# A change to a kernel

A Trainium2 kernel in raw Bass. Each change is traced through the code before it is run; then its result is given, and at the end why.

## The inputs

From the reference program:

~~~python
kernel_name = 'mk_recurrent_d1_jaxref_r8_4da4af'
~~~

The reference program's inputs, by name, type and shape:

~~~text
L0_attn_x: float32 [8, 512, 128]
L0_attn_Wkqv: float32 [4, 128, 384]
L0_attn_Wm1: float32 [4, 128, 256]
L0_attn_bm1: float32 [4, 256]
L0_attn_Wm2: float32 [4, 128, 128]
L0_attn_bm2: float32 [4, 128]
L0_attn_gn_g: float32 [4, 128]
L0_attn_gn_b: float32 [4, 128]
L0_attn_Wf1: float32 [4, 128, 256]
L0_attn_bf1: float32 [4, 256]
L0_attn_Wf2: float32 [4, 256, 128]
L0_attn_bf2: float32 [4, 128]
L0_attn_ln_g: float32 [4, 128]
L0_attn_ln_b: float32 [4, 128]
L0_ffn_gate_w: float32 [128, 8]
L0_ffn_w1: float32 [8, 128, 512]
L0_ffn_b1: float32 [8, 512]
L0_ffn_w2: float32 [8, 512, 128]
L0_ffn_b2: float32 [8, 128]
~~~

## The kernel

This version passes the check below. Parts that the changes do not touch are left out, as marked.

~~~python
import concourse.bass as bass
from concourse import mybir
from contextlib import ExitStack
def retention_moe_kernel(nc, x, Wkqv, Wm1, bm1, Wm2, bm2, gn_g, gn_b, Wf1, bf1, Wf2, bf2, ln_g, ln_b,
                         gate_w, w1, b1, w2, b2, row_floor, out):
    f32 = mybir.dt.float32
    i32 = mybir.dt.int32
    u32 = mybir.dt.uint32
    ALU = mybir.AluOpType
    ACT = mybir.ActivationFunctionType
    AX = mybir.AxisListType.X
    B, S, D = x.shape
    L = Wkqv.shape[0]
    E, FF = w1.shape[0], w1.shape[2]
    P = 128
    C = S // P
    KF = FF // P
    NT = B * C
    TOK = B * S
    SLOT_TILES = (TOK + E * (P - 1)) // P
    H1 = D + 1
    ROW = D + 2
    EPS = 1e-5
    TILE_LAG = 3
    TURN_TILES = SLOT_TILES // (L - 1)
    TILES = SLOT_TILES + TILE_LAG
    assert D == P and SLOT_TILES % (L - 1) == 0 and KF == C and B == 2 * L and TURN_TILES == 13
    x_slots = nc.dram_tensor("x_slots", [TILES * P, ROW], f32, kind="Internal").ap()
    y_rows = nc.dram_tensor("y_rows", [TOK + TILES * P, D], f32, kind="Internal").ap()
    ctx = ExitStack()
    with ctx:
        def sb(name, shape, dt=f32):
            return ctx.enter_context(nc.sbuf_tensor(name, shape, dt))
        def sem(name):
            return ctx.enter_context(nc.semaphore(name))
        pair = ctx.enter_context(nc.psum_tensor("pair", [P, 2, 512], f32))
        bank = {k: ctx.enter_context(nc.psum_tensor(f"bank{k}", [P, 512], f32)) for k in range(2, 8)}
        x_sb = sb("x_sb", [P, NT, D])
        xn = sb("xn", [P, NT, ROW])
# ... lines 40 to 48 left out
        all_f1 = sb("all_f1", [P, L, 2 * D])
# ... lines 50 to 52 left out
        NPAR = 9
        GATE_B, VAL_B, W2_B, GN_G, GN_B, F_B, LN_G, LN_B = 0, 1, 2, 3, 4, 5, 7, 8
        all_par = sb("all_par", [P, L, NPAR])
# ... lines 56 to 63 left out
        ident = sb("ident", [P, P])
        causal = sb("causal", [P, P])
        before = sb("before", [P, P])
        ones = sb("ones", [P, 2 * P])
        mean_of = sb("mean_of", [P, P])
        half_neg = sb("half_neg", [P, C])
# ... lines 70 to 83 left out
        zhat = sb("zhat", [P, 2, C, D])
# ... lines 85 to 87 left out
        rs3 = sb("rs3", [P, C])
        ln_st = sb("ln_st", [P, 2, C, 6])
        ln_mv = sb("ln_mv", [P, 2, C, 2])
        ln_ve = sb("ln_ve", [P, 2, C])
        ln_rs = sb("ln_rs", [P, 2, C])
        ln_nb = sb("ln_nb", [P, 2, C])
        gs_st = sb("gs_st", [P, 6])
        gs_mv = sb("gs_mv", [P, 2])
        gs = sb("gs", [P, 2])
        gn_m = sb("gn_m", [P, 2])
        gn_nv = sb("gn_nv", [P, 1])
        gn_ve = sb("gn_ve", [P, 1])
        gn_rs = sb("gn_rs", [P, 1])
# ... lines 101 to 103 left out
        NROWS = 10 * L
        R_BM1, R_BM2, R_GG, R_GB, R_BF1, R_BF2, R_LG, R_LB = (L * k for k in (0, 2, 3, 4, 5, 7, 8, 9))
        rows = sb("rows", [NROWS, P])
        rowsT = sb("rowsT", [P, NROWS])
        wkqv_sb = moe_b1[:, 0:3, :].rearrange("p e f -> p (e f)").rearrange("p (l f) -> p l f", l=L)
        wm1_sb = moe_b1[:, 3:5, :].rearrange("p e f -> p (e f)").rearrange("p (l f) -> p l f", l=L)
        wT_sb = [moe_b1[:, 5 + i, 0:3 * D] for i in range(2)]
        fill = moe_b1[:, 7, 0:H1]
        fill_id = sb("fill_id", [P, TILES], i32)
        TE = NT * E
# ... lines 114 to 150 left out
        w2_in, f1_in, f2_in, ln_in = sem("w2_in"), sem("f1_in"), sem("f2_in"), sem("ln_in")
        experts_in, bias1_in = sem("experts_in"), sem("bias1_in")
        const_made = sem("const_made")
        fill_made, filled_out = sem("fill_made"), sem("filled_out")
        col_made, ids_made = sem("col_made"), sem("ids_made")
        ln_chain, ln_var, ln_rstd = sem("ln_chain"), sem("ln_var"), sem("ln_rstd")
        ln_shift = sem("ln_shift")
        xn_done, pe_xT, xT_done, pe_gate = sem("xn_done"), sem("pe_xT"), sem("xT_done"), sem("pe_gate")
        pe_wT, wT_done, pe_prod, prod_done = sem("pe_wT"), sem("wT_done"), sem("pe_prod"), sem("prod_done")
        pe_rows, rows_done, pe_fb, par_done = sem("pe_rows"), sem("rows_done"), sem("pe_fb"), sem("par_done")
        r_step, r_exp, pe_prefix, route_done = sem("r_step"), sem("r_exp"), sem("pe_prefix"), sem("route_done")
        r_shift = sem("r_shift")
        scattered = sem("scattered")
        m_set, w_set, w2_set = sem("m_set"), sem("w_set"), sem("w2_set")
        f1_set, f2_set, ln_set = sem("f1_set"), sem("f2_set"), sem("ln_set")
        pe_S, pe_q, pe_A, pe_u, pe_uT = sem("pe_S"), sem("pe_q"), sem("pe_A"), sem("pe_u"), sem("pe_uT")
# ... lines 167 to 174 left out
        z_done, hg_done, htok_done, hT_done = sem("z_done"), sem("hg_done"), sem("htok_done"), sem("hT_done")
# ... lines 176 to 185 left out
        def need(eng, s, v):
            if not isinstance(v, int) or v > 0:
                eng.wait_ge(s, v)
        def alone(eng, s, v):
            eng.wait_ge(s, v)
            if not isinstance(v, int):
                eng.sem_inc(passed, 1)
        def steps(eng, step, turns, width, lag):
            for t in range(width):
                step(0, t)
            with eng.Fori(1, turns) as l:
                for t in range(width):
                    step(l, t)
            for t in range(lag):
                step(turns, t)
        def at(l, t, late, width, count):
            b, l = (t - late) % width, l + (t - late) // width
            if isinstance(l, int) and (l < 0 or l * width + b >= count):
                return None
            return l * width + b, b, l
        LB = L * B
        LAG = 3
        EARLY, LATE, LATER, LAST = range(4)
        TURNS = [[LATE] if t in (0, 3, 5) else [EARLY, LATE] for t in range(B)]
        assert sum(map(len, TURNS)) == TURN_TILES
        def turn(l, t, place):
            if isinstance(l, int) and (l == 0 or l >= L):
                if l == 0 and t == B - 1 and place != EARLY:
                    j = place - LATE
                    return j, TURN_TILES - TILE_LAG + j
                return None
            if place not in TURNS[t]:
                return None
            k = sum(map(len, TURNS[:t])) + TURNS[t].index(place)
            return (l - 1) * TURN_TILES + TILE_LAG + k, k
        def turns_before(l, t, place):
            if isinstance(l, int) and l == 0:
                return max(0, place - LATE) if t == B - 1 else 0
            if isinstance(l, int) and l >= L:
                return TILES
            k = sum(map(len, TURNS[:t])) + sum(p < place for p in TURNS[t])
            return (l - 1) * TURN_TILES + TILE_LAG + k
        def expert(eng, loaded, j, k, behind):
            if behind == TILE_LAG and k >= 2:
                return loaded[k - 2]
            e = eng.value_load(tile_e[0:1, bass.ds(j - behind, 1)], min_val=0, max_val=E - 1)
            if behind == 1:
                loaded[k] = e
            return e
        def first_turns(j):
            return isinstance(j, int) and j < TILE_LAG
        def buffer_of(k):
            return k % 4 if k < 12 else 4
        def used_before(l, k):
            return (l - 1) * (3 if k < 12 else 1) + (k // 4 if k < 12 else 0)
        @block.sync
        def _(sp):
            def load_x(b):
                sp.dma_start(x_sb[:, b * C:(b + 1) * C, :],
                             x[b].rearrange("(c p) d -> p c d", p=P)).then_inc(x_in[b], 16)
# ... lines 246 to 279 left out
            def load_tile(j, k):
                if not isinstance(j, int):
                    alone(sp, pe_xt, j - TILE_LAG + 1)
                q = buffer_of(k)
                sp.dma_start(xt[q][:, :], x_slots[bass.ds(j * P, P), :]).then_inc(xt_in[q], 16)
# ... lines 285 to 298 left out
            for b in range(B):
                sp.wait_ge(e_o, b + 1)
                sp.dma_start(out[b].rearrange("(c p) d -> p c d", p=P),
                             x_sb[:, b * C:(b + 1) * C, :]).then_inc(out_done, 16)
            sp.wait_ge(out_done, 16 * B)
        @block.gpsimd
        def _(pool):
            pool.memset(ones[:, :], 1.0).then_inc(const_made, 1)
            pool.memset(half_neg[:, :], -0.5).then_inc(const_made, 1)
            pool.memset(mean_of[:, :], 1.0 / D).then_inc(const_made, 1)
            pool.wait_ge(const_made, 1)
# ... lines 310 to 316 left out
            pool.iota(fill_id[:, :], pattern=[[P, TILES]], base=TOK, channel_multiplier=1)\
                .then_inc(fill_made, 1)
            pool.memset(xn[:, :, D:H1], 1.0).then_inc(col_made, 1)
            pool.memset(htok[:, :, D:H1], 1.0).then_inc(col_made, 1)
            pool.iota(xn[:, :, H1:ROW].rearrange("p t w -> p (t w)").bitcast(i32), pattern=[[P, NT]],
                      base=0, channel_multiplier=1).then_inc(ids_made, 1)
            pool.iota(iota_e[:, :], pattern=[[1, E]], base=-E, channel_multiplier=0,
                      allow_small_or_imprecise_dtypes=True).then_inc(ids_made, 1)
            pool.iota(tile_at[:, :], pattern=[[1, TILES]], base=0, channel_multiplier=0,
                      allow_small_or_imprecise_dtypes=True).then_inc(ids_made, 1)
            pool.iota(filled[:, :], pattern=[[P, NT]], base=0, channel_multiplier=0,
                      allow_small_or_imprecise_dtypes=True).then_inc(ids_made, 1)
            def ln_pow(k, b):
                pool.wait_ge(ln_var, k + 1)
                pool.tensor_tensor(ln_rs[:, b % 2, :], ln_ve[:, b % 2, :], half_neg[:, :], ALU.pow)\
                    .then_inc(ln_rstd, 1)
            pool.wait_ge(const_made, 6)
            for b in range(B):
                ln_pow(b, b)
            def set_m(l):
                need(pool, pe_q, (l + 1) * B)
                pool.tensor_copy(m_l[:, :], next_m[:, l, :]).then_inc(m_set, 1)
            def set_w(l):
                need(pool, pe_a, l * B)
                need(pool, th_done, l * B)
                need(pool, gg_done, l * B)
                need(pool, act_done, l * B)
                pool.tensor_copy(par[:, GATE_B:VAL_B + 1], all_par[:, l, GATE_B:VAL_B + 1])
                pool.tensor_copy(w_l[:, :], all_w[:, l, :]).then_inc(w_set, 1)
            def set_w2(l):
                need(pool, pe_w2, l * B)
                need(pool, gn_affine, l * B)
                pool.tensor_copy(w2_l[:, :], all_w2[:, l, :])
                pool.tensor_copy(par[:, W2_B:GN_B + 1], all_par[:, l, W2_B:GN_B + 1]).then_inc(w2_set, 1)
            def set_f1(l):
                need(pool, G_done, l * B * 2)
                pool.tensor_copy(par[:, F_B:F_B + 2], all_par[:, l, F_B:F_B + 2])
                pool.tensor_copy(f1_l[:, :], all_f1[:, l, :]).then_inc(f1_set, 1)
            def set_f2(l):
                need(pool, pe_z, l * B)
                pool.tensor_copy(f2_l[:, :, :], all_f2[:, l, :, :]).then_inc(f2_set, 1)
            def set_ln(l):
                need(pool, hT_done, l * B)
                need(pool, htok_done, l * B)
                pool.tensor_copy(par[:, LN_G:LN_B + 1], all_par[:, l, LN_G:LN_B + 1])
                pool.tensor_copy(lg_l[:, :], all_lg[:, l, :])
                pool.tensor_copy(lb_l[:, :], all_lb[:, l, :]).then_inc(ln_set, 1)
            pool.wait_ge(prod_done, L)
            pool.wait_ge(par_done, 1)
            pool.wait_ge(w2_in, 16)
            pool.wait_ge(f1_in, 16)
            pool.wait_ge(f2_in, 16)
            pool.wait_ge(ln_in, 32)
            def scatter(first, last):
                for k in range(first, last):
                    pool.indirect_dma_start(x_slots[:, :], bass.IndirectOffsetOnAxis(ap=pos[:, k:k + 1], axis=0),
                                            xn[:, k, :], None).then_inc(scattered, 16)
            def step(l, t):
                first = isinstance(l, int) and l == 0
# ... lines 376 to 378 left out
                if w := at(l, t, 3, B, LB):
                    n, b, _ = w
                    if b == 0:
                        pool.wait_ge(ln_set, w[2] + 1)
                    pool.wait_ge(z_done, n + 1)
                    pool.tensor_tensor(hg[:, :, :], zhat[:, b % 2, :, :],
                                       lg_l[:, :].unsqueeze(1).broadcast_to([P, C, D]), ALU.mult)\
# ... lines 386 to 397 left out
                    {0: set_w, 1: set_f1, 2: set_ln, B - 1: set_m}[t](l)
                tile_rows(l, t, LATE)
                if w := at(l, t, 1, B, LB):
                    pool.wait_ge(gn_var, w[0] + 1)
                    pool.tensor_tensor(gn_rs[:, :], gn_ve[:, :], half_neg[:, 0:1], ALU.pow).then_inc(gn_rstd, 1)
                if w := at(l, t, 2, B, LB):
                    ln_pow(w[0] + B, w[1])
                if w := at(l, t, 1, B, LB):
                    n, b, _ = w
                    pool.wait_ge(gn_done, n + 1)
                    pool.tensor_tensor(y_sb[:, :], gn_sb[:, :], hT[:, b, :], ALU.add).then_inc(y_done, 1)
            def tile_rows(l, t, place):
                w = turn(l, t, place)
                if w is None or first_turns(w[0]):
                    return
                j, k = w
                q = buffer_of(k)
                pool.wait_ge(yt_out[q], 16 * (1 + used_before(l, k)))
                pool.tensor_copy(tile_ids[q][:, :], slot_ids[:, bass.ds(j - TILE_LAG, 1)]).then_inc(ids_set, 1)
                alone(pool, ids_set, j - TILE_LAG + 1)
                alone(pool, yt_done, j - TILE_LAG + 1)
                pool.indirect_dma_start(y_rows[:, :], bass.IndirectOffsetOnAxis(ap=tile_ids[q][:, :], axis=0),
                                        yt[q][:, :], None).then_inc(yt_out[q], 16)
            pool.tensor_copy(m_l[:, :], next_m[:, L - 1, :]).then_inc(m_set, 1)
            for t in range(B):
# ... lines 423 to 427 left out
            for q in range(5):
                pool.indirect_dma_start(y_rows[:, :], bass.IndirectOffsetOnAxis(ap=tile_ids[q][:, :], axis=0),
                                        yt[q][:, :], None).then_inc(yt_out[q], 16)
            pool.wait_ge(ids_in, 16)
            with pool.Fori(1, L) as l:
# ... lines 433 to 438 left out
            for b in range(B):
                of_b = slice(b * C, (b + 1) * C)
                pool.tensor_tensor(sw[:, of_b, 0:D], htok[:, of_b, 0:D],
                                   half_w[:, of_b].unsqueeze(2).broadcast_to([P, C, D]), ALU.mult).then_inc(e_sw, 1)
            for b in range(B):
                pool.wait_ge(e_s, b + 1)
                pool.tensor_tensor(x_sb[:, b * C:(b + 1) * C, :], x_sb[:, b * C:(b + 1) * C, :],
                                   u_sb[:, :, :] if b % 2 else A_sb[:, :, :], ALU.add).then_inc(e_o, 1)
        @block.scalar
        def _(act):
            act.dma_start(wkqv_sb, Wkqv.rearrange("l p f -> p l f")).then_inc(kqv_in, 16)
            def ln_apply(k, b, dst, src, done):
                act.wait_ge(ln_shift, k + 1)
                for c in range(C):
                    last = act.activation(dst(c), src(c), ACT.Identity, bias=ln_nb[:, b % 2, c:c + 1],
                                          scale=ln_rs[:, b % 2, c:c + 1])
                last.then_inc(done, 1)
            for b in range(B + 1):
                if b < B:
                    ln_apply(b, b, lambda c: xn[:, b * C + c, 0:D], lambda c: x_sb[:, b * C + c, :], xn_done)
                if b < L:
                    act.wait_ge(pe_wT, b + 1)
                    need(act, pe_prod, b - 1)
                    act.activation(wT_sb[b % 2], bank[2 + b % 2][:, 0:3 * D], ACT.Copy).then_inc(wT_done, 1)
                if b:
                    act.wait_ge(pe_xT, b)
                    act.activation(hT[:, b - 1, :], pair[:, (b - 1) % 2, :], ACT.Copy).then_inc(xT_done, 1)
            def tile_in(l, t, place):
                w = turn(l, t, place)
                if w is not None and not (isinstance(w[0], int) and w[0] < 2):
                    act.wait_ge(pe_hT, w[0] - 1)
                    act.activation(h_T[:, :], bank[4][:, :], ACT.Copy).then_inc(hT_copied, 1)
            def tile_gelu(w):
                if w is not None and not (isinstance(w[0], int) and w[0] < 1):
                    act.wait_ge(hb_done, w[0])
                    act.activation(h_act[:, :], h_in[:, :], ACT.Gelu).then_inc(h_done, 1)
            def last_turn(l, t):
                if isinstance(l, int) and (l == 0 or t > 0):
                    return None
                return turn(l, t - 1, LATE) if t else ((l - 1) * TURN_TILES + TILE_LAG - 1, TURN_TILES - 1)
            def step(l, t):
                first = isinstance(l, int) and l == 0
                if w := at(l, t, 0, B, LB):
                    act.wait_ge(pe_q, w[0] + 1)
                    act.activation(q_sb[:, :], pair[:, 0, :], ACT.Copy).then_inc(q_done, 1)
                    if isinstance(l, int) and l == 0 and t == 0:
                        act.wait_ge(r_shift, 1)
                        act.activation(r_a[:, :, :], r_c[:, :, :], ACT.Exp).then_inc(r_exp, 1)
                tile_gelu(last_turn(l, t))
                if w := at(l, t, 3, B, LB):
                    n, b, _ = w
                    need(act, hg_done, n - 1)
                    ln_apply(n + B, b, lambda c: zhat[:, b % 2, c, :], lambda c: bank[7][:, c * D:(c + 1) * D], z_done)
                if w := at(l, t, 1, B, LB):
                    act.wait_ge(pe_g, w[0] + 1)
                    act.activation(th_sb[:, :], bank[3][:, :], ACT.Tanh, bias=par[:, GATE_B:GATE_B + 1],
                                   scale=0.5).then_inc(th_done, 1)
                    act.activation(gg_sb[:, :], bank[3][:, :], ACT.Identity, bias=par[:, GATE_B:GATE_B + 1],
                                   scale=0.5).then_inc(gg_done, 1)
                tile_in(l, t, EARLY)
                if w := at(l, t, 3, B, LB):
# ... lines 500 to 503 left out
                    act.activation(hT[:, b, :], pair[:, 1, :], ACT.Identity, bias=par[:, LN_B:LN_B + 1],
                                   scale=par[:, LN_G:LN_G + 1]).then_inc(hT_done, 1)
                tile_gelu(turn(l, t, EARLY))
                if w := at(l, t, 2, B, LB):
                    for k in range(2):
                        act.wait_ge(pe_f1, w[0] * 2 + k + 1)
                        act.activation(G_sb[:, k, :], bank[3 + k][:, :], ACT.Gelu,
                                       bias=par[:, F_B + k:F_B + k + 1]).then_inc(G_done, 1)
                for place in (LATE, LATER, LAST):
                    tile_in(l, t, place)
                    if place == LATE and (w := at(l, t, 0, B, LB)):
                        act.wait_ge(pe_uT, w[0] + 1)
                        act.activation(uT_sb[:, :], bank[2][:, :], ACT.Copy).then_inc(uT_done, 1)
                    if place == LATE and (w := at(l, t, 1, B, LB)):
                        act.wait_ge(gn_affine, w[0] + 1)
                        act.activation(gn_sb[:, :], bank[6][:, :], ACT.Identity, bias=gn_bi[:, :],
                                       scale=gn_sc[:, :]).then_inc(gn_done, 1)
                    if first and place < LAST:
                        tile_gelu(turn(l, t, place))
# ... lines 523 to 530 left out
                    last = act.activation((th_sb if b % 2 else gg_sb)[:, c * D:(c + 1) * D],
                                          y_tok[:, b, c * D:(c + 1) * D], ACT.Tanh, scale=half_w[:, k:k + 1])
                last.then_inc(e_th, 1)
        @block.vector
        def _(dve):
            loaded = {}
            def ln_stats(k, b, src):
                for c in range(C):
                    last = dve.bn_stats(ln_st[:, b % 2, c, :], src(c))
                last.then_inc(ln_chain, 1)
                alone(dve, ln_chain, 2 * k + 1)
                for c in range(C):
                    last = dve.bn_aggr(ln_mv[:, b % 2, c, :], ln_st[:, b % 2, c, :])
                last.then_inc(ln_chain, 1)
                dve.wait_ge(ln_chain, 2 * k + 2)
                dve.tensor_scalar(ln_ve[:, b % 2, :], ln_mv[:, b % 2, :, 1], EPS, None, ALU.add)\
                    .then_inc(ln_var, 1)
            def ln_shifts(k, b):
                dve.wait_ge(ln_rstd, k + 1)
                dve.scalar_tensor_tensor(ln_nb[:, b % 2, :], ln_mv[:, b % 2, :, 0], -1.0, ln_rs[:, b % 2, :],
                                         ALU.mult, ALU.mult).then_inc(ln_shift, 1)
            bm1T = rowsT[:, R_BM1:R_BM1 + 2 * L].rearrange("p (l k) -> p l k", k=2)
            bf1T = rowsT[:, R_BF1:R_BF1 + 2 * L].rearrange("p (l k) -> p l k", k=2)
            def products(l):
                dve.wait_ge(pe_prod, l + 1)
                src = bank[4 + l % 2]
                dve.tensor_copy(next_m[:, (l - 1) % L, :], src[:, 0:D])
                dve.tensor_copy(all_w[:, l, :], src[:, D:3 * D]).then_inc(prod_done, 1)
            for b in range(B + 1):
                if b < B:
                    dve.wait_ge(x_in[b], 16)
                    need(dve, xn_done, b - 1)
                    ln_stats(b, b, lambda c: x_sb[:, b * C + c, :])
                if b:
                    ln_shifts(b - 1, b - 1)
                if 2 <= b < 2 + L:
                    products(b - 2)
                if b == B - 1:
                    dve.wait_ge(pe_rows, 1)
                    dve.tensor_copy(rowsT[:, :], bank[6][:, 0:NROWS]).then_inc(rows_done, 1)
                    dve.wait_ge(rows_done, 1)
                    dve.tensor_scalar(all_par[:, :, GATE_B], bm1T[:, :, 1], 0.5, None, ALU.mult)
                    dve.tensor_copy(all_par[:, :, VAL_B], bm1T[:, :, 0])
                    dve.tensor_copy(all_par[:, :, W2_B], rowsT[:, R_BM2:R_BM2 + L])
                    dve.tensor_copy(all_par[:, :, GN_G], rowsT[:, R_GG:R_GG + L])
                    dve.tensor_tensor(all_par[:, :, GN_B], rowsT[:, R_GB:R_GB + L], rowsT[:, R_BF2:R_BF2 + L],
                                      ALU.add)
                    dve.tensor_copy(all_par[:, :, LN_G], rowsT[:, R_LG:R_LG + L])
                    dve.tensor_copy(all_par[:, :, LN_B], rowsT[:, R_LB:R_LB + L])
            dve.wait_ge(pe_fb, 1)
            dve.tensor_tensor(all_par[:, :, F_B:F_B + 2], bf1T, bank[6][:, NROWS:NROWS + 2 * L]
                              .rearrange("p (l k) -> p l k", k=2), ALU.subtract).then_inc(par_done, 1)
            done = [0]
            def chain(inst):
                inst.then_inc(r_step, 1)
                done[0] += 1
                dve.wait_ge(r_step, done[0])
            def over_e(v):
                return v.unsqueeze(2).broadcast_to([P, NT, E])
            def over_t(v):
                return v.unsqueeze(1).broadcast_to([P, NT, E])
            def choose():
# ... lines 593 to 595 left out
                chain(dve.tensor_reduce(r_mx[:, :], r_lg[:, :, :], AX, ALU.max))
                dve.tensor_tensor(r_c[:, :, :], r_lg[:, :, :], over_e(r_mx[:, :]), ALU.subtract).then_inc(r_shift, 1)
                chain(dve.tensor_tensor(r_oh[:, :, :], r_lg[:, :, :], over_e(r_mx[:, :]), ALU.is_equal))
                chain(dve.tensor_tensor(r_lg[:, :, :], r_oh[:, :, :], over_t(iota_e[:, :]), ALU.mult))
# ... lines 600 to 604 left out
                chain(dve.reciprocal(weight[:, :], r_sum[:, :]))
                dve.tensor_scalar(half_w[:, :], weight[:, :], 0.5, None, ALU.mult).then_inc(e_half, 1)
            def place():
                dve.wait_ge(pe_prefix, 1)
# ... lines 609 to 633 left out
            def step(l, t):
# ... lines 635 to 650 left out
                if w := at(l, t, 1, B, LB):
# ... lines 652 to 658 left out
                    dve.scalar_tensor_tensor(act_sb[:, :], bank[2][:, :], par[:, VAL_B:VAL_B + 1], gate_t[:, :],
                                             ALU.add, ALU.mult).then_inc(act_done, 1)
                tile_hidden(l, t, EARLY)
                if w := at(l, t, 0, B, LB):
# ... lines 663 to 675 left out
                    dve.tensor_tensor(u_sb[:, :, :].rearrange("p (k c) d -> p k c d", k=2), u_pair[:, :, :, 0:D],
                                      rs3[:, :].rearrange("p (k c) -> p k c", k=2).unsqueeze(3)
                                      .broadcast_to([P, 2, C // 2, D]), ALU.mult).then_inc(u_done, 1)
                if w := at(l, t, 1, B, LB):
                    n, b, _ = w
                    dve.wait_ge(pe_w2, n + 1)
                    if b == 0:
                        dve.wait_ge(w2_set, w[2] + 1)
                    dve.bn_stats(gs_st[:, :], bank[6][:, :]).then_inc(gs_chain, 1)
                    alone(dve, gs_chain, n * 3 + 1)
                    dve.bn_aggr(gs_mv[:, :], gs_st[:, :]).then_inc(gs_chain, 1)
                    dve.wait_ge(gs_chain, n * 3 + 2)
                    dve.tensor_tensor(gs[:, 0:1], gs_mv[:, 0:1], par[:, W2_B:W2_B + 1], ALU.add).then_inc(gs_chain, 1)
                    dve.wait_ge(gs_chain, n * 3 + 3)
                    dve.scalar_tensor_tensor(gs[:, 1:2], gs[:, 0:1], gs[:, 0:1], gs_mv[:, 1:2], ALU.mult, ALU.add)\
                        .then_inc(gs_done, 1)
                for place_ in (LATE, LATER, LAST):
                    tile_out(l, t, place_)
                    tile_expert(l, t, place_)
                    if place_ == LATE and (w := at(l, t, 1, B, LB)):
# ... lines 696 to 699 left out
                        dve.scalar_tensor_tensor(gn_nv[:, :], gn_m[:, 0:1], gn_m[:, 0:1], gn_m[:, 1:2],
                                                 ALU.mult, ALU.subtract).then_inc(gn_chain, 1)
                        dve.wait_ge(gn_chain, n * 4 + 2)
                        dve.tensor_scalar(gn_ve[:, :], gn_nv[:, :], -1.0, EPS, ALU.mult, ALU.add).then_inc(gn_var, 1)
                    if place_ == LATE and (w := at(l, t, 2, B, LB)):
                        dve.wait_ge(pe_z, w[0] + 1)
                        ln_stats(w[0] + B, w[1], lambda c: bank[7][:, c * D:(c + 1) * D])
                    if place_ == LATE and (w := at(l, t, 1, B, LB)):
                        n, b, _ = w
                        dve.wait_ge(gn_rstd, n + 1)
                        dve.tensor_tensor(gn_sc[:, :], gn_rs[:, :], par[:, GN_G:GN_G + 1], ALU.mult).then_inc(gn_chain, 1)
                        dve.tensor_tensor(gn_d[:, :], par[:, W2_B:W2_B + 1], gn_m[:, 0:1], ALU.subtract)\
                            .then_inc(gn_chain, 1)
                        dve.wait_ge(gn_chain, n * 4 + 4)
                        dve.scalar_tensor_tensor(gn_bi[:, :], gn_d[:, :], gn_sc[:, :], par[:, GN_B:GN_B + 1],
                                                 ALU.mult, ALU.add).then_inc(gn_affine, 1)
                    tile_hidden(l, t, place_)
                    if place_ == LATE and (w := at(l, t, 2, B, LB)):
                        ln_shifts(w[0] + B, w[1])
                if isinstance(l, int) and l == 0 and t < 2:
                    (choose, place)[t]()
            def tile_out(l, t, place_):
                w = turn(l, t, place_)
                if w is None or first_turns(w[0]):
                    return
                j, k = w
                q = buffer_of(k)
                e = expert(dve, loaded, j, k, TILE_LAG)
                bias = moe_b2[:, bass.ds(e, 1), :].rearrange("p a f -> p (a f)")
                dve.wait_ge(yt_out[q], 16 * (1 + used_before(l, k)))
                dve.wait_ge(pe_y, j - TILE_LAG + 1)
                dve.tensor_tensor(yt[q][:, :], bank[5][:, 0:D], bias, ALU.add).then_inc(yt_done, 1)
            def tile_expert(l, t, place_):
                w = turn(l, t, place_)
                if w is not None and not (isinstance(w[0], int) and w[0] < 1):
                    expert(dve, loaded, w[0], w[1], 1)
            def tile_hidden(l, t, place_):
                w = turn(l, t, place_)
                if w is None:
                    return
                j, k = w
                dve.wait_ge(pe_xt, j + 1)
                dve.tensor_copy(xtT[:, :], bank[4][:, 0:P]).then_inc(xtT_done, 1)
                if not (isinstance(j, int) and j < 1):
                    if isinstance(j, int) and j == 1:
                        dve.wait_ge(experts_in, 48)
                        dve.wait_ge(bias1_in, 16)
                    need(dve, h_done, j - 1)
                    dve.wait_ge(pe_h, j)
                    dve.tensor_tensor(h_in[:, :], bank[5][:, :], moe_b1[:, bass.ds(loaded[k], 1), :]
                                      .rearrange("p a f -> p (a f)"), ALU.add).then_inc(hb_done, 1)
            steps(dve, step, L, B, LAG)
            for b in range(B):
                dve.wait_ge(e_th, b + 1)
                f = (th_sb if b % 2 else gg_sb)
                dve.scalar_tensor_tensor(f[:, :], f[:, :], 1.0, y_tok[:, b, :], ALU.add, ALU.mult).then_inc(e_t, 1)
                dve.wait_ge(e_t, b + 1)
                dve.wait_ge(e_sw, b + 1)
                need(dve, e_o, b - 1)
                dve.tensor_tensor((u_sb if b % 2 else A_sb)[:, :, :], f[:, :].rearrange("p (c d) -> p c d", c=C),
                                  sw[:, b * C:(b + 1) * C, 0:D], ALU.mult).then_inc(e_s, 1)
        @block.tensor
        def _(pe):
# ... lines 763 to 765 left out
            def weights_T(l):
                need(pe, wT_done, l - 1)
                for j, part in enumerate((1, 0, 2)):
                    last = pe.transpose(bank[2 + l % 2][:, j * D:(j + 1) * D],
                                        wkqv_sb[:, l, part * D:(part + 1) * D], ident[:, :])
                last.then_inc(pe_wT, 1)
            def products(l):
                pe.wait_ge(wT_done, l + 1)
                need(pe, prod_done, l - 1)
                dst, src = bank[4 + l % 2], wT_sb[l % 2]
                mm(dst[:, 0:D], src[:, 0:D], src[:, D:2 * D], start=True, stop=True)
                mm(dst[:, D:3 * D], src[:, 2 * D:3 * D], wm1_sb[:, l, :], start=True, stop=True).then_inc(pe_prod, 1)
            def logits(b):
                pe.wait_ge(xT_done, b + 1)
                for c in range(C):
                    k = b * C + c
                    last = mm(bank[7][:, k * E:(k + 1) * E], hT[:, b, c * P:(c + 1) * P], gate_sb[:, :],
                              start=True, stop=True)
                last.then_inc(pe_gate, 1)
            for b in range(B):
                pe.wait_ge(xn_done, b + 1)
                need(pe, xT_done, b - 1)
                for c in range(C):
                    last = pe.transpose(pair[:, b % 2, c * P:(c + 1) * P], xn[:, b * C + c, 0:D], ident[:, :])
                last.then_inc(pe_xT, 1)
                if b == 0:
                    pe.wait_ge(kqv_in, 16)
                if b < L:
                    weights_T(b)
                if 1 <= b <= L:
                    if b == 1:
                        pe.wait_ge(m1_in, 16)
                    products(b - 1)
                if b >= L:
                    if b == L:
                        pe.wait_ge(gate_in, 16)
                    logits(b - L)
                if b == B - 2:
                    pe.wait_ge(rows_in, 16 * 8)
                    pe.transpose(bank[6][:, 0:NROWS], rows[:, :], ident[0:NROWS, 0:NROWS]).then_inc(pe_rows, 1)
            pe.wait_ge(rows_done, 1)
            pe.wait_ge(f1_in, 16)
            for l in range(L):
                for k in range(2):
                    i = NROWS + 2 * l + k
                    last = mm(bank[6][:, i:i + 1], all_f1[:, l, k * D:(k + 1) * D],
                              rowsT[:, R_BF2 + l:R_BF2 + l + 1], start=True, stop=True)
            last.then_inc(pe_fb, 1)
            pe.wait_ge(col_made, 2)
            pe.wait_ge(prod_done, L)
            pe.wait_ge(xT_done, B)
            def tile_back(l, t, place, gelu_read):
                w = turn(l, t, place)
                if w is None:
                    return
                j, k = w
                if not first_turns(j):
                    e = expert(pe, loaded, j, k, TILE_LAG)
                    of_e = [moe_w2[:, bass.ds(e, 1), i, :].rearrange("p a d -> p (a d)") for i in range(KF)]
                    pe.wait_ge(hT_copied, j - 2)
                    pe.wait_ge(hb_done, j - 1)
                    for i in range(KF):
                        last = mm(bank[5][:, 0:D], h_T[:, i * P:(i + 1) * P], of_e[i],
                                  start=i == 0, stop=i == KF - 1)
                    last.then_inc(pe_y, 1)
                if not (isinstance(j, int) and j < 2):
                    pe.wait_ge(h_done, j - 1)
                    pe.wait_ge(xtT_done, j)
                    pe.wait_ge(G_done, gelu_read)
                    for i in range(KF):
                        last = pe.transpose(bank[4][:, i * P:(i + 1) * P], h_act[:, i * P:(i + 1) * P], ident[:, :])
                    last.then_inc(pe_hT, 1)
            def tile_front(l, t, place, gelu_read):
                w = turn(l, t, place)
                if w is None:
                    return
                j, k = w
                if not (isinstance(j, int) and j < 1):
                    e = expert(pe, loaded, j, k, 1)
                    of_e = moe_w1[:, bass.ds(e, 1), :].rearrange("p a f -> p (a f)")
                    if isinstance(j, int) and j == 1:
                        pe.wait_ge(experts_in, 48)
                    pe.wait_ge(xtT_done, j)
                    if isinstance(j, int):
                        need(pe, hb_done, j - 1)
                    need(pe, yt_done, j - 2)
                    mm(bank[5][:, :], xtT[:, :], of_e,
                       start=True, stop=True).then_inc(pe_h, 1)
                q = buffer_of(k)
                before_l = used_before(l, k) + (1 if q >= 2 else 0) if not isinstance(l, int) else 0
                pe.wait_ge(xt_in[q], 16 * (before_l + 1))
                need(pe, hT_copied, j - 1)
                pe.wait_ge(G_done, gelu_read)
                pe.transpose(bank[4][:, 0:P], xt[q][:, 0:D], ident[:, :]).then_inc(pe_xt, 1)
            def step(l, t):
                first = isinstance(l, int) and l == 0
# ... lines 862 to 897 left out
                if w := at(l, t, 3, B, LB):
                    n, b, _ = w
                    pe.wait_ge(z_done, n + 1)
                    need(pe, S_done, n + LAG + 1 if not (isinstance(n, int) and n + LAG >= LB) else LB)
                    need(pe, u_done, n + LAG if not (isinstance(n, int) and n + LAG >= LB) else LB)
# ... lines 903 to 932 left out
                if w := at(l, t, 1, B, LB):
                    n, b, _ = w
                    pe.wait_ge(act_done, n + 1)
                    if b == 0:
                        pe.wait_ge(w2_set, w[2] + 1)
                    need(pe, gn_done, n)
                    mm(bank[6][:, :], w2_l[:, :], act_sb[:, :], start=True, stop=True).then_inc(pe_w2, 1)
                tile_back(l, t, LATE, n2 * 2 + 2)
                if w := at(l, t, 2, B, LB):
                    n, b, _ = w
                    need(pe, z_done, n)
                    pe.wait_ge(G_done, 2 * n + 2)
                    if b == 0:
# ... lines 946 to 952 left out
                if w := at(l, t, 1, B, LB):
# ... lines 954 to 956 left out
                    pe.wait_ge(gg_done, n + 1)
                    mm(bank[3][:, 0:2], mean_of[:, :], gs[:, :], start=True, stop=True).then_inc(pe_gn, 1)
                tile_front(l, t, LATE, n2 * 2 + 2)
                if w := at(l, t, 0, B, LB):
# ... lines 961 to 963 left out
                    for c in range(C):
                        last = pe.transpose(bank[2][:, c * P:(c + 1) * P], u_sb[:, c, :], ident[:, :])
                    last.then_inc(pe_uT, 1)
                for place in (LATER, LAST):
                    tile_back(l, t, place, n2 * 2 + 2)
                    tile_front(l, t, place, n2 * 2 + 2)
                if isinstance(l, int) and l == 0 and t == 0:
                    pe.wait_ge(r_shift, 2)
                    oh = r_oh[:, :, :].rearrange("p t e -> p (t e)")
                    mm(bank[5][:, 0:TE], before[:, :], oh, start=True, stop=True)
                    mm(bank[5][:, TE:2 * TE], ones[:, 0:P], oh, start=True, stop=True).then_inc(pe_prefix, 1)
                if isinstance(l, int) and l == 0 and t == B - 2:
                    pe.wait_ge(route_done, 1)
            steps(pe, step, L, B, LAG)
_INS = ['L0_attn_x', 'L0_attn_Wkqv', 'L0_attn_Wm1', 'L0_attn_bm1', 'L0_attn_Wm2', 'L0_attn_bm2', 'L0_attn_gn_g',
        'L0_attn_gn_b', 'L0_attn_Wf1', 'L0_attn_bf1', 'L0_attn_Wf2', 'L0_attn_bf2', 'L0_attn_ln_g', 'L0_attn_ln_b',
        'L0_ffn_gate_w', 'L0_ffn_w1', 'L0_ffn_b1', 'L0_ffn_w2', 'L0_ffn_b2']
def kernel(**inputs):
# ... lines 982 to 987 left out
    for name in _INS:
        a = np.ascontiguousarray(inputs[name])
        arrays[f"in_{name}"] = a
        args.append(nc.dram_tensor(f"in_{name}", a.shape, mb.dt.from_np(a.dtype), kind="ExternalInput").ap())
    B, S, D = inputs['L0_attn_x'].shape
    i = np.arange(S, dtype=np.float32).reshape(S // 128, 128).T
    arrays["row_floor"] = np.ascontiguousarray(np.sqrt(np.float32(D)) * (1 + np.sqrt(i))).astype(np.float32)
    args.append(nc.dram_tensor("row_floor", arrays["row_floor"].shape, mb.dt.float32, kind="ExternalInput").ap())
    out = nc.dram_tensor("out", (B, S, D), mb.dt.float32, kind="ExternalOutput").ap()
# ... lines 997 to 1000 left out
~~~

## The check

Each version is built for the chip and then run in the instruction-level simulator with its race detector on. The run must end, and the outputs must be finite and agree with the reference within bounds. A version can fail by a data race, a semaphore race, a deadlock, NaN or inf, wrong values, a read of memory that it has not written, or a refusal by the build. The simulator fills memory that was never written with NaN and refuses most reads of bytes that still belong to an earlier tile.

## Change 1, to the kernel above

~~~diff
--- before.py
+++ after.py
@@ -91,6 +91,11 @@
         ln_ve = sb("ln_ve", [P, 2, C])
         ln_rs = sb("ln_rs", [P, 2, C])
         ln_nb = sb("ln_nb", [P, 2, C])
+        x_st = sb("x_st", [P, NT, 6])
+        x_mv = sb("x_mv", [P, NT, 2])
+        x_ve = sb("x_ve", [P, NT])
+        x_rs = sb("x_rs", [P, NT])
+        x_nb = sb("x_nb", [P, NT])
         gs_st = sb("gs_st", [P, 6])
         gs_mv = sb("gs_mv", [P, 2])
         gs = sb("gs", [P, 2])
@@ -155,9 +160,12 @@
         col_made, ids_made = sem("col_made"), sem("ids_made")
         ln_chain, ln_var, ln_rstd = sem("ln_chain"), sem("ln_var"), sem("ln_rstd")
         ln_shift = sem("ln_shift")
+        x_chain, x_var, x_rstd, x_shift = sem("x_chain"), sem("x_var"), sem("x_rstd"), sem("x_shift")
+        xn_last = sem("xn_last")
         xn_done, pe_xT, xT_done, pe_gate = sem("xn_done"), sem("pe_xT"), sem("xT_done"), sem("pe_gate")
         pe_wT, wT_done, pe_prod, prod_done = sem("pe_wT"), sem("wT_done"), sem("pe_prod"), sem("prod_done")
-        pe_rows, rows_done, pe_fb, par_done = sem("pe_rows"), sem("rows_done"), sem("pe_fb"), sem("par_done")
+        pe_rows, rows_done, pe_fb, fb_done = sem("pe_rows"), sem("rows_done"), sem("pe_fb"), sem("fb_done")
+        par_done = sem("par_done")
         r_step, r_exp, pe_prefix, route_done = sem("r_step"), sem("r_exp"), sem("pe_prefix"), sem("route_done")
         r_shift = sem("r_shift")
         scattered = sem("scattered")
@@ -332,7 +340,9 @@
                     .then_inc(ln_rstd, 1)
             pool.wait_ge(const_made, 6)
             for b in range(B):
-                ln_pow(b, b)
+                of_b = slice(b * C, (b + 1) * C)
+                pool.wait_ge(x_var, b + 1)
+                pool.tensor_tensor(x_rs[:, of_b], x_ve[:, of_b], half_neg[:, :], ALU.pow).then_inc(x_rstd, 1)
             def set_m(l):
                 need(pool, pe_q, (l + 1) * B)
                 pool.tensor_copy(m_l[:, :], next_m[:, l, :]).then_inc(m_set, 1)
@@ -350,6 +360,8 @@
                 pool.tensor_copy(par[:, W2_B:GN_B + 1], all_par[:, l, W2_B:GN_B + 1]).then_inc(w2_set, 1)
             def set_f1(l):
                 need(pool, G_done, l * B * 2)
+                if isinstance(l, int) and l == 0:
+                    pool.wait_ge(fb_done, 1)
                 pool.tensor_copy(par[:, F_B:F_B + 2], all_par[:, l, F_B:F_B + 2])
                 pool.tensor_copy(f1_l[:, :], all_f1[:, l, :]).then_inc(f1_set, 1)
             def set_f2(l):
@@ -401,7 +413,7 @@
                     pool.wait_ge(gn_var, w[0] + 1)
                     pool.tensor_tensor(gn_rs[:, :], gn_ve[:, :], half_neg[:, 0:1], ALU.pow).then_inc(gn_rstd, 1)
                 if w := at(l, t, 2, B, LB):
-                    ln_pow(w[0] + B, w[1])
+                    ln_pow(w[0], w[1])
                 if w := at(l, t, 1, B, LB):
                     n, b, _ = w
                     pool.wait_ge(gn_done, n + 1)
@@ -447,22 +459,22 @@
         @block.scalar
         def _(act):
             act.dma_start(wkqv_sb, Wkqv.rearrange("l p f -> p l f")).then_inc(kqv_in, 16)
-            def ln_apply(k, b, dst, src, done):
-                act.wait_ge(ln_shift, k + 1)
-                for c in range(C):
-                    last = act.activation(dst(c), src(c), ACT.Identity, bias=ln_nb[:, b % 2, c:c + 1],
-                                          scale=ln_rs[:, b % 2, c:c + 1])
-                last.then_inc(done, 1)
             for b in range(B + 1):
                 if b < B:
-                    ln_apply(b, b, lambda c: xn[:, b * C + c, 0:D], lambda c: x_sb[:, b * C + c, :], xn_done)
-                if b < L:
-                    act.wait_ge(pe_wT, b + 1)
-                    need(act, pe_prod, b - 1)
-                    act.activation(wT_sb[b % 2], bank[2 + b % 2][:, 0:3 * D], ACT.Copy).then_inc(wT_done, 1)
+                    act.wait_ge(x_shift, b + 1)
+                    for c in range(C - 1):
+                        k = b * C + c
+                        last = act.activation(xn[:, k, 0:D], x_sb[:, k, :], ACT.Identity, bias=x_nb[:, k:k + 1],
+                                              scale=x_rs[:, k:k + 1])
+                    last.then_inc(xn_done, 1)
                 if b:
                     act.wait_ge(pe_xT, b)
                     act.activation(hT[:, b - 1, :], pair[:, (b - 1) % 2, :], ACT.Copy).then_inc(xT_done, 1)
+                if 1 <= b <= L:
+                    act.wait_ge(pe_wT, b)
+                    need(act, pe_prod, b - 2)
+                    act.activation(wT_sb[(b - 1) % 2], bank[2 + (b - 1) % 2][:, 0:3 * D], ACT.Copy)\
+                        .then_inc(wT_done, 1)
             def tile_in(l, t, place):
                 w = turn(l, t, place)
                 if w is not None and not (isinstance(w[0], int) and w[0] < 2):
@@ -488,7 +500,11 @@
                 if w := at(l, t, 3, B, LB):
                     n, b, _ = w
                     need(act, hg_done, n - 1)
-                    ln_apply(n + B, b, lambda c: zhat[:, b % 2, c, :], lambda c: bank[7][:, c * D:(c + 1) * D], z_done)
+                    act.wait_ge(ln_shift, n + 1)
+                    for c in range(C):
+                        last = act.activation(zhat[:, b % 2, c, :], bank[7][:, c * D:(c + 1) * D], ACT.Identity,
+                                              bias=ln_nb[:, b % 2, c:c + 1], scale=ln_rs[:, b % 2, c:c + 1])
+                    last.then_inc(z_done, 1)
                 if w := at(l, t, 1, B, LB):
                     act.wait_ge(pe_g, w[0] + 1)
                     act.activation(th_sb[:, :], bank[3][:, :], ACT.Tanh, bias=par[:, GATE_B:GATE_B + 1],
@@ -534,9 +550,9 @@
         @block.vector
         def _(dve):
             loaded = {}
-            def ln_stats(k, b, src):
+            def ln_stats(k, b):
                 for c in range(C):
-                    last = dve.bn_stats(ln_st[:, b % 2, c, :], src(c))
+                    last = dve.bn_stats(ln_st[:, b % 2, c, :], bank[7][:, c * D:(c + 1) * D])
                 last.then_inc(ln_chain, 1)
                 alone(dve, ln_chain, 2 * k + 1)
                 for c in range(C):
@@ -556,30 +572,49 @@
                 src = bank[4 + l % 2]
                 dve.tensor_copy(next_m[:, (l - 1) % L, :], src[:, 0:D])
                 dve.tensor_copy(all_w[:, l, :], src[:, D:3 * D]).then_inc(prod_done, 1)
-            for b in range(B + 1):
+            x_steps = [0]
+            def x_step(inst):
+                inst.then_inc(x_chain, 1)
+                x_steps[0] += 1
+                return x_steps[0]
+            for b in range(B + 2):
                 if b < B:
                     dve.wait_ge(x_in[b], 16)
-                    need(dve, xn_done, b - 1)
-                    ln_stats(b, b, lambda c: x_sb[:, b * C + c, :])
-                if b:
-                    ln_shifts(b - 1, b - 1)
-                if 2 <= b < 2 + L:
-                    products(b - 2)
+                    for c in range(C):
+                        last = dve.bn_stats(x_st[:, b * C + c, :], x_sb[:, b * C + c, :])
+                    alone(dve, x_chain, x_step(last))
+                    for c in range(C):
+                        last = dve.bn_aggr(x_mv[:, b * C + c, :], x_st[:, b * C + c, :])
+                    dve.wait_ge(x_chain, x_step(last))
+                    of_b = slice(b * C, (b + 1) * C)
+                    dve.tensor_scalar(x_ve[:, of_b], x_mv[:, of_b, 1], EPS, None, ALU.add).then_inc(x_var, 1)
+                if 1 <= b <= B:
+                    of_b = slice((b - 1) * C, b * C)
+                    dve.wait_ge(x_rstd, b)
+                    dve.scalar_tensor_tensor(x_nb[:, of_b], x_mv[:, of_b, 0], -1.0, x_rs[:, of_b],
+                                             ALU.mult, ALU.mult).then_inc(x_shift, 1)
+                if 1 <= b <= B:
+                    k = b * C - 1
+                    dve.wait_ge(x_shift, b)
+                    dve.tensor_scalar(xn[:, k, 0:D], x_sb[:, k, :], x_rs[:, k:k + 1], x_nb[:, k:k + 1],
+                                      ALU.mult, ALU.add).then_inc(xn_last, 1)
+                if 4 <= b < 4 + L:
+                    products(b - 4)
                 if b == B - 1:
                     dve.wait_ge(pe_rows, 1)
                     dve.tensor_copy(rowsT[:, :], bank[6][:, 0:NROWS]).then_inc(rows_done, 1)
-                    dve.wait_ge(rows_done, 1)
-                    dve.tensor_scalar(all_par[:, :, GATE_B], bm1T[:, :, 1], 0.5, None, ALU.mult)
-                    dve.tensor_copy(all_par[:, :, VAL_B], bm1T[:, :, 0])
-                    dve.tensor_copy(all_par[:, :, W2_B], rowsT[:, R_BM2:R_BM2 + L])
-                    dve.tensor_copy(all_par[:, :, GN_G], rowsT[:, R_GG:R_GG + L])
-                    dve.tensor_tensor(all_par[:, :, GN_B], rowsT[:, R_GB:R_GB + L], rowsT[:, R_BF2:R_BF2 + L],
-                                      ALU.add)
-                    dve.tensor_copy(all_par[:, :, LN_G], rowsT[:, R_LG:R_LG + L])
-                    dve.tensor_copy(all_par[:, :, LN_B], rowsT[:, R_LB:R_LB + L])
-            dve.wait_ge(pe_fb, 1)
-            dve.tensor_tensor(all_par[:, :, F_B:F_B + 2], bf1T, bank[6][:, NROWS:NROWS + 2 * L]
-                              .rearrange("p (l k) -> p l k", k=2), ALU.subtract).then_inc(par_done, 1)
+            dve.wait_ge(rows_done, 1)
+            dve.tensor_scalar(all_par[:, :, GATE_B], bm1T[:, :, 1], 0.5, None, ALU.mult)
+            dve.tensor_copy(all_par[:, :, VAL_B], bm1T[:, :, 0])
+            dve.tensor_copy(all_par[:, :, W2_B], rowsT[:, R_BM2:R_BM2 + L])
+            dve.tensor_copy(all_par[:, :, GN_G], rowsT[:, R_GG:R_GG + L])
+            dve.tensor_tensor(all_par[:, :, GN_B], rowsT[:, R_GB:R_GB + L], rowsT[:, R_BF2:R_BF2 + L], ALU.add)
+            dve.tensor_copy(all_par[:, :, LN_G], rowsT[:, R_LG:R_LG + L])
+            dve.tensor_copy(all_par[:, :, LN_B], rowsT[:, R_LB:R_LB + L]).then_inc(par_done, 1)
+            def gelu_bias():
+                dve.wait_ge(pe_fb, 1)
+                dve.tensor_tensor(all_par[:, :, F_B:F_B + 2], bf1T, bank[6][:, 0:2 * L]
+                                  .rearrange("p (l k) -> p l k", k=2), ALU.subtract).then_inc(fb_done, 1)
             done = [0]
             def chain(inst):
                 inst.then_inc(r_step, 1)
@@ -703,7 +738,7 @@
                         dve.tensor_scalar(gn_ve[:, :], gn_nv[:, :], -1.0, EPS, ALU.mult, ALU.add).then_inc(gn_var, 1)
                     if place_ == LATE and (w := at(l, t, 2, B, LB)):
                         dve.wait_ge(pe_z, w[0] + 1)
-                        ln_stats(w[0] + B, w[1], lambda c: bank[7][:, c * D:(c + 1) * D])
+                        ln_stats(w[0], w[1])
                     if place_ == LATE and (w := at(l, t, 1, B, LB)):
                         n, b, _ = w
                         dve.wait_ge(gn_rstd, n + 1)
@@ -715,7 +750,9 @@
                                                  ALU.mult, ALU.add).then_inc(gn_affine, 1)
                     tile_hidden(l, t, place_)
                     if place_ == LATE and (w := at(l, t, 2, B, LB)):
-                        ln_shifts(w[0] + B, w[1])
+                        ln_shifts(w[0], w[1])
+                if isinstance(l, int) and l == 0 and t == 0:
+                    gelu_bias()
                 if isinstance(l, int) and l == 0 and t < 2:
                     (choose, place)[t]()
             def tile_out(l, t, place_):
@@ -782,8 +819,11 @@
                     last = mm(bank[7][:, k * E:(k + 1) * E], hT[:, b, c * P:(c + 1) * P], gate_sb[:, :],
                               start=True, stop=True)
                 last.then_inc(pe_gate, 1)
+            for _ in range(4):
+                mm(bank[7][:, 0:2 * P], ident[:, :], ones[:, :], start=True, stop=True)
             for b in range(B):
                 pe.wait_ge(xn_done, b + 1)
+                pe.wait_ge(xn_last, b + 1)
                 need(pe, xT_done, b - 1)
                 for c in range(C):
                     last = pe.transpose(pair[:, b % 2, c * P:(c + 1) * P], xn[:, b * C + c, 0:D], ident[:, :])
@@ -792,10 +832,10 @@
                     pe.wait_ge(kqv_in, 16)
                 if b < L:
                     weights_T(b)
-                if 1 <= b <= L:
-                    if b == 1:
+                if 2 <= b < 2 + L:
+                    if b == 2:
                         pe.wait_ge(m1_in, 16)
-                    products(b - 1)
+                    products(b - 2)
                 if b >= L:
                     if b == L:
                         pe.wait_ge(gate_in, 16)
@@ -803,14 +843,6 @@
                 if b == B - 2:
                     pe.wait_ge(rows_in, 16 * 8)
                     pe.transpose(bank[6][:, 0:NROWS], rows[:, :], ident[0:NROWS, 0:NROWS]).then_inc(pe_rows, 1)
-            pe.wait_ge(rows_done, 1)
-            pe.wait_ge(f1_in, 16)
-            for l in range(L):
-                for k in range(2):
-                    i = NROWS + 2 * l + k
-                    last = mm(bank[6][:, i:i + 1], all_f1[:, l, k * D:(k + 1) * D],
-                              rowsT[:, R_BF2 + l:R_BF2 + l + 1], start=True, stop=True)
-            last.then_inc(pe_fb, 1)
             pe.wait_ge(col_made, 2)
             pe.wait_ge(prod_done, L)
             pe.wait_ge(xT_done, B)
@@ -936,6 +968,8 @@
                     if b == 0:
                         pe.wait_ge(w2_set, w[2] + 1)
                     need(pe, gn_done, n)
+                    if isinstance(n, int) and n == 0:
+                        pe.wait_ge(fb_done, 1)
                     mm(bank[6][:, :], w2_l[:, :], act_sb[:, :], start=True, stop=True).then_inc(pe_w2, 1)
                 tile_back(l, t, LATE, n2 * 2 + 2)
                 if w := at(l, t, 2, B, LB):
@@ -967,6 +1001,13 @@
                 for place in (LATER, LAST):
                     tile_back(l, t, place, n2 * 2 + 2)
                     tile_front(l, t, place, n2 * 2 + 2)
+                if start:
+                    pe.wait_ge(rows_done, 1)
+                    pe.wait_ge(f1_in, 16)
+                    for i in range(2 * L):
+                        last = mm(bank[6][:, i:i + 1], all_f1[:, i // 2, i % 2 * D:(i % 2 + 1) * D],
+                                  rowsT[:, R_BF2 + i // 2:R_BF2 + i // 2 + 1], start=True, stop=True)
+                    last.then_inc(pe_fb, 1)
                 if isinstance(l, int) and l == 0 and t == 0:
                     pe.wait_ge(r_shift, 2)
                     oh = r_oh[:, :, :].rearrange("p t e -> p (t e)")
~~~

### Trace

1. Hunks in order.
   - SBUF: adds `x_st`, `x_mv`, `x_ve`, `x_rs`, `x_nb`.
   - Semaphores: adds `x_chain`, `x_var`, `x_rstd`, `x_shift`, `xn_last`, `fb_done`.
   - Pool: the x power reads `x_ve`; `set_f1(0)` waits on `fb_done`; `ln_pow` is counted from 0.
   - ScalarE: normalises C-1 chunks per batch; the `wT_sb` copy comes one iteration later; the z apply is inlined.
   - VectorE: x statistics use own buffers; the last chunk of `xn` is written here; `products` moves to b=4..; the parameter copies follow the loop; `gelu_bias` reads `bank[6][:, 0:2 * L]`.
   - TensorE: four extra matmuls into bank 7; a wait on `xn_last`; `products` moves to b=2..; the `pe_fb` matmuls move into `step` under `if start:`; the first w2 matmul waits on `fb_done`.

2. Sizes. `TURN_TILES == 13` with three single turns forces 3 + 2(B-3) = 13, so B=8 and L=4. `moe_b1[:, 7, 0:H1]` fits E=8, `wkqv_sb` over 12·D columns fits KF=C=4, and NT=32. The new SBUF is 768+256+3·128 = 1408 bytes per partition, a small growth.

3. x statistics on VectorE. Batch b writes `x_st[:, 4b..4b+3]`, and `alone(dve, x_chain, x_step(last))` attaches the increment before the wait is emitted. Values are 1,2 for b=0, 9,10 for b=4 and 15,16 for b=7. Only VectorE increments `x_chain`. `alone` gets an int, so it adds nothing to `passed`. Removed with the old code is `need(dve, xn_done, b - 1)`, which protected the parity buffers; each batch now owns its columns, so there is no reuse to protect.

4. Does every reader of `x_rs` and `x_nb` wait? Pool waits `x_var >= b+1`, writes `x_rs` and increments `x_rstd`. VectorE at iteration b waits `x_rstd >= b` for batch b-1, writes `x_nb` and increments `x_shift`. ScalarE waits `x_shift >= b+1`, which covers `x_rs` through VectorE's own wait. VectorE's last-chunk `tensor_scalar` waits `x_shift >= b`, so its same-engine read of `x_nb` is fenced; the Trainium skill says a same-engine read-after-write needs such a wait. Both pointer scalars are fp32 `[P, 1]` operands, and the skill only requires that the two share a dtype.

5. Who reads `xn[:, 4b-1, 0:D]`, now written by VectorE? TensorE waits `xn_done >= b+1` and `xn_last >= b+1`; between them all four chunks are covered. The scatter DMA reads whole rows at addresses in `pos`; `place` waits on `pe_prefix`, which follows all transposes, and those follow `xn_last`. The exact wait in front of `scatter` is left out, as is most of `place`.

6. Deadlock in the preamble?
   - TensorE b=0 needs `xn_last` 1, from VectorE b=1, which needs only `x_rstd` 1.
   - TensorE b=2 runs `weights_T(2)` (`wT_done` 1) and `products(0)` (`wT_done` 1); ScalarE b=1 gives that after `pe_wT` 1.
   - ScalarE b=3 copies wT(2) into `wT_sb[0]` and needs `pe_prod` 1, given by TensorE b=2, which needs `xn_done` 3 from ScalarE b=2.
   - ScalarE b=4 needs `pe_prod` 2, from TensorE b=3, which needs `xn_done` 4 from ScalarE b=3.
   - TensorE b=4 needs `prod_done` 1, from VectorE b=4, whose `products(0)` needs `pe_prod` 1.
   - TensorE b=5 needs `wT_done` 4 and `prod_done` 2, from VectorE b=5.
   - VectorE b=7 waits `pe_prod` 4 (TensorE b=5, needing `xn_last` 6) and then `pe_rows`, TensorE b=6, needing `xn_last` 7 and `xn_done` 7. Both come from work VectorE b=7 issues above that wait.
   The order has no cycle.

7. Bank ownership there. `weights_T(2)` rewrites bank 2 after `wT_done` 1, the ScalarE read. `products(2)` rewrites bank 4 after `prod_done` 1, the VectorE read. The `pair` halves keep `need(pe, xT_done, b - 1)`. No two engines meet in these banks.

8. Bank 6. The row transpose is read by the `rowsT` copy, which increments `rows_done`; TensorE waits for it, then writes columns 0..7 (i=0: `all_f1[:, 0, 0:128]`; i=7: `all_f1[:, 3, 128:256]`, row column `R_BF2+3`). `gelu_bias` waits `pe_fb` and reads columns 0:8. The next printed writer, w2 with n=0, waits `fb_done`. Layout `(l k)` with k=2 matches i=2l+k.

9. Could `pe_fb` cycle with `choose`? At l=0, t=0 ScalarE finishes `q_sb`, then waits `r_shift` 1, which VectorE gives in `choose`, after `gelu_bias`, after `pe_fb`. TensorE issues `pe_fb` after the uT transposes; those need `u_done`, produced by VectorE before `gelu_bias`. The uT copy on ScalarE comes later and nothing printed at t=0 needs it. TensorE waits `r_shift` only after `pe_fb`. Pool's `set_f1(0)` sits at t=1, after VectorE's t=0. No cycle.

10. `if start:` uses a name that no printed line of the TensorE `step` defines. Lines 862 to 897 of that same function are left out, right after `first = ...`. The diff does not add it, so a definition there is the only source; if it is absent the build stops. Its value must be true once, at l=0, t=0, for step 9 to hold.

11. Parameter copies. Pool waits `par_done` 1 before any `set_*`; the increment is on the last of seven copies, after `dve.wait_ge(rows_done, 1)`. The F_B columns are no longer covered by it; their first reader, `set_f1(0)`, waits `fb_done`. Later layers follow on the same queue.

12. z normalisation. `ln_var`, `ln_rstd`, `ln_shift` and `ln_chain` now start at zero and every user moved: `ln_pow(w[0], w[1])`, `ln_stats(w[0], w[1])`, `ln_shifts(w[0], w[1])`, `act.wait_ge(ln_shift, n + 1)`. For n=0 the chain waits are 1 and 2; for n=31 they are 63 and 64. These agree.

13. The four added matmuls read `ident` and `ones` ahead of the loop. Is there a wait on `const_made` in front? Previously the first read of `ident` came after `xn_done`, which Pool's `pool.wait_ge(const_made, 6)` covers transitively, so the old code would be ordered either way. The new reads need a direct TensorE wait. Lines 763 to 765, directly above, are left out; they must hold `mm`, `loaded` and may hold such a wait. Printed lines cannot decide it. The output is harmless: bank 7 columns 0:256 are one bank, written by TensorE only, and `logits` restarts with `start=True`.

14. Weighing. Every printed count, buffer and bank closes. The riskiest new access is the read of `ident` and `ones` in step 13; without a constant wait it would be a race with Pool's memset. A missing `start` would be a build failure. Neither is shown by printed lines, so the forecast is a pass, with the `xn_last` wait closing the main new write.

Verdict before the run: it passes the check (chance of passing: 69 in 100).

### Result

The version passed the check.

## Why change 1 passed

A near version deadlocked:

~~~text
DeadlockException: Deadlock detected!
simulate(): machine quiescent with 25 timeline(s) still parked — deadlock:
  core 0 I-1650: parked on SemWait { wait: SyncWait { sync_type: semaphore, id: 139, ant_name: Some("pe_prod"), wait_mode: sem_ge_imm, wait_value: Some(1), wait_reg: None }, receive_overhead_ns: 7 }
  core 0 I-306: parked on SemWait { wait: SyncWait { sync_type: semaphore, id: 129, ant_name: Some("x_var"), wait_mode: sem_ge_imm, wait_value: Some(5), wait_reg: None }, receive_overhead_ns: 35 }
[cut]
~~~

From that version to this one:

~~~diff
--- before.py
+++ after.py
@@ -594,6 +594,4 @@
                     dve.scalar_tensor_tensor(x_nb[:, of_b], x_mv[:, of_b, 0], -1.0, x_rs[:, of_b],
                                              ALU.mult, ALU.mult).then_inc(x_shift, 1)
-                if 3 <= b < 3 + L:
-                    products(b - 3)
                 if 1 <= b <= B:
                     k = b * C - 1
@@ -601,4 +599,6 @@
                     dve.tensor_scalar(xn[:, k, 0:D], x_sb[:, k, :], x_rs[:, k:k + 1], x_nb[:, k:k + 1],
                                       ALU.mult, ALU.add).then_inc(xn_last, 1)
+                if 4 <= b < 4 + L:
+                    products(b - 4)
                 if b == B - 1:
                     dve.wait_ge(pe_rows, 1)
~~~

The version holds because VectorE issues the last chunk of `xn` ahead of any `products` wait that depends on it. TensorE at b=2 passes `pe.wait_ge(xn_last, b + 1)` (value 3) before `products(0)` raises `pe_prod` to 1. `xn_last` 3 comes from VectorE at b=3, since that iteration writes batch 2.

In the near version `products(b - 3)` stood ahead of that write. At b=3 VectorE waited for `pe_prod` 1 while the instruction giving `xn_last` 3 sat behind it in its own stream, and TensorE needed 3 first. The message fits: I-1650 is parked on `pe_prod` 1 (likely VectorE), and I-306 on `x_var` 5 (likely Pool at b=4), since VectorE had supplied only four. The message does not name the engines and is cut.

Now `products(b - 4)` follows the `xn_last` increment: at b=4 `pe_prod` 1 needs `xn_last` 3, issued one iteration earlier. By the code, either the new place or the later iteration alone would break this cycle; not run. At b=7 `pe_prod` 4 needs `xn_last` 6, and `pe_rows` needs 7, issued above that wait. The rule comes from the code: a wait must not precede, on its own queue, an increment that its producer needs.

On a chip. No chip run of this version is shown, and a pass in the simulator leaves that open.

The trace in hindsight. Step 6 decided it, but left out the critical edge: TensorE b=2 also needs `xn_last` 3, from VectorE b=3. Of the two chunk counts it listed only `xn_done` 3 there.

A false phrase in step 6: VectorE b=1 "needs only `x_rstd` 1". Before that it also waits `x_in[1]` 16 and `x_chain` 3 and 4, and after it `x_shift` 1. None of these closes a cycle. Step 5 is also wrong that the scatter reads rows at addresses in `pos`: it reads `xn[:, k, :]` and writes the rows of `x_slots` that `pos` names. Step 10 is too narrow in calling lines 862 to 897 the only source of `start`: other left-out lines of that function, such as 903 to 932, also stand ahead of its use.

Step 14 ranked the `ident` and `ones` read as riskiest; the near version's run shows that the wait order was a risk too. Steps 10 and 13, and parts of 5 and 9, rested on left-out lines. The pass settles that `start` is defined and that the checker saw no race on the constants.

To carry over. When one engine both produces chunks and waits on another engine's result in a software-pipelined loop, check for each such wait which chunk count its producer needs, and that the increment giving that count is issued earlier on the waiting queue.
